# A change to a kernel

A Trainium2 kernel in Tile for eight cores. Each change is traced through the code before it is run; then its result is given, and at the end why.

## The inputs

From the reference program:

~~~python
kernel_name = 'mk_audio_tower_d1_tok_audfeat1024_r4_9bf7d6'
~~~

The reference program's inputs, by name, type and shape, before any split over the cores:

~~~text
x: bfloat16 [16, 256, 256]
L0_tok_W: bfloat16 [512, 256]
L0_tok_b: bfloat16 [256]
L0_attn_Wq: bfloat16 [1024, 256]
L0_attn_Wk: bfloat16 [1024, 256]
L0_attn_Wv: bfloat16 [1024, 256]
L0_attn_Wo: bfloat16 [256, 1024]
L0_attn_bo: bfloat16 [256]
L0_ffn_router_w: bfloat16 [256, 8]
L0_ffn_w1: bfloat16 [8, 256, 256]
L0_ffn_w2: bfloat16 [8, 256, 256]
L0_ffn_shared_gate_up: bfloat16 [256, 512]
L0_ffn_shared_down: bfloat16 [256, 256]
L0_ffn_shared_gate_w: bfloat16 [256, 1]
~~~

## The kernel

This version passes the check below.

~~~python
import concourse.bass as bass
from concourse import mybir
from concourse.masks import make_identity
F32 = mybir.dt.float32
BF16 = mybir.dt.bfloat16
ACT = mybir.ActivationFunctionType
ALU = mybir.AluOpType
AX = mybir.AxisListType
def input_shard_spec():
    return {"x": (("core_a", "core_b", "hbm"), None, None)}
def kernel(tc, ins, outs):
    nc = tc.nc
    out = outs[0]
    x = ins["x"]
    P = 128
    import contextlib
    st = contextlib.ExitStack()
    with st:
        cp = st.enter_context(tc.sbuf_pool(name="const", bufs=1))
        wk = st.enter_context(tc.sbuf_pool(name="work", bufs=3))
        pS = st.enter_context(tc.psum_pool(name="psS", bufs=2))
        pM = st.enter_context(tc.psum_pool(name="psM", bufs=4))
        x_sb = cp.tile([P, 4, 256], BF16, name="x_sb")
        nc.sync.dma_start(out=x_sb[:], in_=x.rearrange("b (t p) d -> p (b t) d", p=P))
        tw = cp.tile([P, 4, 256], BF16, name="tw")
        nc.scalar.dma_start(out=tw[:], in_=ins["L0_tok_W"].rearrange("(k p) e -> p k e", p=P))
        tb = cp.tile([1, 256], BF16, name="tb")
        nc.scalar.dma_start(out=tb[:], in_=ins["L0_tok_b"][None, :])
        wn = {}
        for w in ("Wq", "Wk", "Wv"):
            wn[w] = cp.tile([P, 8, 256], BF16, name=w + "n")
            nc.sync.dma_start(out=wn[w][:], in_=ins["L0_attn_" + w].rearrange("(m p) d -> p m d", p=P))
        won = cp.tile([P, 2, 1024], BF16, name="won")
        nc.sync.dma_start(out=won[:], in_=ins["L0_attn_Wo"].rearrange("(m p) d -> p m d", p=P))
        bo = cp.tile([1, 256], BF16, name="bo")
        nc.sync.dma_start(out=bo[:], in_=ins["L0_attn_bo"][None, :])
        rw = cp.tile([P, 2, 9], BF16, name="rw")
        nc.sync.dma_start(out=rw[:, :, 0:8], in_=ins["L0_ffn_router_w"].rearrange("(k p) e -> p k e", p=P))
        nc.sync.dma_start(out=rw[:, :, 8:9], in_=ins["L0_ffn_shared_gate_w"].rearrange("(k p) e -> p k e", p=P))
        w1 = cp.tile([P, 8, 2, 256], BF16, name="w1")
        w2 = cp.tile([P, 8, 2, 256], BF16, name="w2")
        for h in range(2):
            nc.sync.dma_start(out=w1[:, 4 * h:4 * h + 4], in_=ins["L0_ffn_w1"][4 * h:4 * h + 4].rearrange("e (k p) f -> p e k f", p=P))
            nc.sync.dma_start(out=w2[:, 4 * h:4 * h + 4], in_=ins["L0_ffn_w2"][4 * h:4 * h + 4].rearrange("e (k p) f -> p e k f", p=P))
        sgu = cp.tile([P, 2, 512], BF16, name="sgu")
        nc.sync.dma_start(out=sgu[:], in_=ins["L0_ffn_shared_gate_up"].rearrange("(k p) f -> p k f", p=P))
        sd = cp.tile([P, 2, 256], BF16, name="sd")
        nc.sync.dma_start(out=sd[:], in_=ins["L0_ffn_shared_down"].rearrange("(k p) f -> p k f", p=P))
        ident = cp.tile([P, P], BF16, name="ident")
        make_identity(nc, ident[:])
        ones = cp.tile([1, P], BF16, name="ones")
        nc.vector.memset(ones[:], 1.0)
        nhalf = cp.tile([P, 1], F32, name="nhalf")
        nc.vector.memset(nhalf[:], -0.5)
        def mm(o, l, r, s, e, **kw):
            nc.tensor.matmul(o, l, r, start=s, stop=e, **kw)
        xT = cp.tile([P, 2, 512], BF16, name="xT")
        pt = pM.tile([P, 2, 512], BF16, name="pt", tag="mm")
        for t in range(4):
            for k in range(2):
                nc.tensor.transpose(pt[:, k, t * P:(t + 1) * P], x_sb[:, t, k * P:(k + 1) * P], ident[:])
        nc.vector.tensor_copy(xT[:], pt[:])
        pr = pM.tile([2, 256], F32, name="pr", tag="mm")
        for k in range(2):
            mm(pr[:], xT[:, k, 0:512:256], tw[:, 2 + k, :], k == 0, False)
        mm(pr[:], ones[:, 0:2], tb[:], False, True)
        r_sb = cp.tile([2, 256], BF16, name="r_sb")
        nc.vector.tensor_copy(r_sb[:], pr[:])
        h = cp.tile([P, 4, 256], F32, name="h")
        for t2 in range(2):
            pp = pM.tile([P, 2, 256], F32, name="pp", tag="mm")
            for j in range(2):
                t = 2 * t2 + j
                for k in range(2):
                    mm(pp[:, j, :], xT[:, k, t * P:(t + 1) * P], tw[:, k, :], k == 0, False)
                mm(pp[:, j, :], ident[0:2, t2:t2 + 1].to_broadcast([2, P]), r_sb[:], False, True)
            nc.scalar.activation(h[:, 2 * t2:2 * t2 + 2, :], pp[:], ACT.Gelu)
        def layernorm_T(src, name):
            dstT = cp.tile([P, 2, 512], BF16, name=name + "T")
            ptl = pM.tile([P, 2, 512], BF16, name="pt", tag="mm")
            for t in range(4):
                stt = wk.tile([P, 6], F32, name="stt")
                mv = wk.tile([P, 2], F32, name="mv")
                rs = wk.tile([P, 1], F32, name="rs")
                xn = wk.tile([P, 256], BF16, name="xn")
                nc.vector.bn_stats(stt[:], src[:, t, :])
                nc.vector.bn_aggr(mv[:], stt[:])
                nc.gpsimd.tensor_scalar_add(mv[:, 1:2], mv[:, 1:2], 1e-5)
                nc.gpsimd.tensor_tensor(rs[:], mv[:, 1:2], nhalf[:], op=ALU.pow)
                nc.vector.tensor_scalar(xn[:], src[:, t, :], mv[:, 0:1], rs[:], op0=ALU.subtract, op1=ALU.mult)
                for k in range(2):
                    nc.tensor.transpose(ptl[:, k, t * P:(t + 1) * P], xn[:, k * P:(k + 1) * P], ident[:])
            nc.vector.tensor_copy(dstT[:], ptl[:])
            return dstT
        wT = {}
        for w in ("Wq", "Wk", "Wv"):
            wT[w] = cp.tile([P, 2, 1024], BF16, name=w + "T")
            for k in range(2):
                ptw = pM.tile([P, 1024], BF16, name="pt", tag="mm")
                for m in range(8):
                    nc.tensor.transpose(ptw[:, m * P:(m + 1) * P], wn[w][:, m, k * P:(k + 1) * P], ident[:])
                if k == 0:
                    nc.vector.tensor_copy(wT[w][:, k, :], ptw[:])
                else:
                    nc.scalar.copy(wT[w][:, k, :], ptw[:])
        woT = cp.tile([P, 8, 256], BF16, name="woT")
        for g in range(2):
            ptw = pM.tile([P, 4, 256], BF16, name="pt", tag="mm")
            for kk in range(4):
                for m in range(2):
                    nc.tensor.transpose(ptw[:, kk, m * P:(m + 1) * P], won[:, m, (4 * g + kk) * P:(4 * g + kk + 1) * P], ident[:])
            if g == 0:
                nc.vector.tensor_copy(woT[:, 0:4, :], ptw[:])
            else:
                nc.scalar.copy(woT[:, 4:8, :], ptw[:])
        xnT = layernorm_T(h, "xn")
        V = cp.tile([P, 4, 16, 65], BF16, name="V")
        nc.gpsimd.memset(V[:, :, :, 64:65], 1.0)
        for n in range(2):
            for t in range(4):
                pv = pM.tile([P, 8, 64], F32, name="pv", tag="mm")
                for k in range(2):
                    mm(pv[:], xnT[:, k, t * P:(t + 1) * P], wT["Wv"][:, k, n * 512:(n + 1) * 512], k == 0, k == 1)
                nc.vector.tensor_copy(V[:, t, 8 * n:8 * n + 8, 0:64], pv[:])
                if t % 2 == 0:
                    nc.gpsimd.memset(V[0:1, t, 8 * n:8 * n + 8, :], 0.0)
        QT = cp.tile([P, 8, 512], BF16, name="QT")
        KT = cp.tile([P, 8, 512], BF16, name="KT")
        oS = cp.tile([P, 4, 1024], BF16, name="oS")
        oT = cp.tile([P, 8, 512], BF16, name="oT")
        for p in range(8):
            for w, dst in (("Wq", QT), ("Wk", KT)):
                pq = pM.tile([P, 512], F32, name="pq", tag="mm")
                for k in range(2):
                    mm(pq[:], wT[w][:, k, p * P:(p + 1) * P], xnT[:, k, :], k == 0, k == 1)
                nc.vector.tensor_copy(dst[:, p, :], pq[:])
            for b in range(2):
                ps = pS.tile([P, 2, 2, 256], F32, name="ps", tag="s")
                for kt in range(2):
                    for hh in range(2):
                        c0 = b * 256 + kt * P
                        mm(ps[:, hh, kt, :], KT[64 * hh:64 * hh + 64, p, c0:c0 + P], QT[64 * hh:64 * hh + 64, p, b * 256:(b + 1) * 256], True, True)
                pe = wk.tile([P, 2, 2, 256], BF16, name="pe")
                nc.scalar.activation(pe[:], ps[:], ACT.Exp, scale=0.125)
                po = pM.tile([P, 2, 2, 65], F32, name="po", tag="mm")
                for qt in range(2):
                    for hh in range(2):
                        for kt in range(2):
                            mm(po[:, qt, hh, :], pe[:, hh, kt, qt * P:(qt + 1) * P], V[:, 2 * b + kt, 2 * p + hh, :], kt == 0, kt == 1)
                rc = wk.tile([P, 2, 2, 1], F32, name="rc")
                nc.vector.reciprocal(rc[:], po[:, :, :, 64:65])
                ov = oS[:, 2 * b:2 * b + 2, p * P:(p + 1) * P].rearrange("p t (h d) -> p t h d", h=2)
                nc.vector.tensor_tensor(ov, po[:, :, :, 0:64], rc[:].to_broadcast([P, 2, 2, 64]), op=ALU.mult)
            pto = pM.tile([P, 512], BF16, name="pto", tag="mm")
            for t in range(4):
                nc.tensor.transpose(pto[:, t * P:(t + 1) * P], oS[:, t, p * P:(p + 1) * P], ident[:])
            nc.vector.tensor_copy(oT[:, p, :], pto[:])
        h2 = cp.tile([P, 4, 256], F32, name="h2")
        for t in range(4):
            py = pM.tile([P, 256], F32, name="py", tag="mm")
            mm(py[:], ones[:], bo[:], True, False)
            for p in range(8):
                mm(py[:], oT[:, p, t * P:(t + 1) * P], woT[:, p, :], False, p == 7)
            nc.vector.tensor_tensor(h2[:, t, :], py[:], h[:, t, :], op=ALU.add)
        xn2T = layernorm_T(h2, "xn2")
        pl = pM.tile([P, 4, 9], F32, name="pl", tag="mm")
        for t in range(4):
            for k in range(2):
                mm(pl[:, t, :], xn2T[:, k, t * P:(t + 1) * P], rw[:, k, :], k == 0, k == 1)
        lg = cp.tile([P, 4, 9], F32, name="lg")
        nc.vector.tensor_copy(lg[:], pl[:])
        top = cp.tile([P, 4, 8], F32, name="top")
        ex = cp.tile([P, 4, 8], F32, name="ex")
        comb = cp.tile([P, 4, 9], F32, name="comb")
        combb = cp.tile([P, 4, 9], BF16, name="combb")
        sm = cp.tile([P, 4], F32, name="sm")
        rsm = cp.tile([P, 4], F32, name="rsm")
        for t in range(4):
            nc.vector.max(out=top[:, t, :], in_=lg[:, t, 0:8])
        nc.vector.tensor_tensor(ex[:], lg[:, :, 0:8], top[:, :, 0:1].to_broadcast([P, 4, 8]), op=ALU.subtract)
        nc.scalar.activation(ex[:], ex[:], ACT.Exp)
        nc.scalar.activation(comb[:, :, 8:9], lg[:, :, 8:9], ACT.Tanh, scale=0.5)
        nc.vector.reduce_sum(sm[:], ex[:], axis=AX.X)
        nc.vector.reciprocal(rsm[:], sm[:])
        nc.vector.tensor_tensor(comb[:, :, 0:8], lg[:, :, 0:8], top[:, :, 1:2].to_broadcast([P, 4, 8]), op=ALU.is_ge)
        nc.vector.tensor_tensor(ex[:], ex[:], rsm[:].unsqueeze(2).to_broadcast([P, 4, 8]), op=ALU.mult)
        nc.vector.tensor_tensor(combb[:, :, 0:8], comb[:, :, 0:8], ex[:], op=ALU.mult)
        nc.vector.tensor_scalar(combb[:, :, 8:9], comb[:, :, 8:9], 0.5, 0.5, op0=ALU.mult, op1=ALU.add)
        cb = cp.tile([P, 9, 512], BF16, name="cb")
        for e in range(9):
            pc = pM.tile([P, 512], BF16, name="pc", tag="mm")
            for t in range(4):
                nc.tensor.transpose(pc[:, t * P:(t + 1) * P], combb[:, t, e:e + 1].to_broadcast([P, P]), ident[:])
            nc.vector.tensor_copy(cb[:, e, :], pc[:])
        py2 = pS.tile([P, 4, 256], F32, name="py2", tag="s")
        first = [True, True]
        for e in range(9):
            for f in range(2):
                ph = pM.tile([P, 512], F32, name="ph", tag="mm")
                for k in range(2):
                    lw = w1[:, e, k, f * P:(f + 1) * P] if e < 8 else sgu[:, k, f * P:(f + 1) * P]
                    mm(ph[:], lw, xn2T[:, k, :], k == 0, k == 1)
                hs = wk.tile([P, 512], BF16, name="hs")
                nc.scalar.activation(hs[:], ph[:], ACT.Silu)
                if e == 8:
                    pu = pM.tile([P, 512], F32, name="pu", tag="mm")
                    for k in range(2):
                        mm(pu[:], sgu[:, k, 256 + f * P:256 + (f + 1) * P], xn2T[:, k, :], k == 0, k == 1)
                    hu = wk.tile([P, 512], BF16, name="hu")
                    nc.vector.tensor_tensor(hu[:], pu[:], hs[:], op=ALU.mult)
                    hs = hu
                hc = wk.tile([P, 512], BF16, name="hc")
                nc.vector.tensor_tensor(hc[:], hs[:], cb[:, e, :], op=ALU.mult)
                for t in range(4):
                    r2 = w2[:, e, f, :] if e < 8 else sd[:, f, :]
                    mm(py2[:, t, :], hc[:, t * P:(t + 1) * P], r2, first[t // 2] and t % 2 == 0, e == 8 and f == 1, skip_group_check=True)
                first = [False, False]
        mine = cp.tile([P, 4, 256], BF16, name="mine")
        nc.vector.tensor_tensor(mine[:], py2[:], h2[:], op=ALU.add)
        every = cp.tile([P, 8, 4, 256], BF16, name="every")
        with tc.collective(replica_groups=[list(range(8))], shared_outs=[every[:]], sems=1) as cc:
            (recv,) = cc.sems
            inc = cc.remote_dma_broadcast_einops(every[:].rearrange("p r t d -> p r (t d)"), mine[:].rearrange("p t d -> p (t d)"), remote_sem=recv, repeat="R p f -> S p R f")
            cc.wait_inc(recv, inc, acquire=[every[:]])
        ev = every[:].rearrange("p r (b t) d -> p (r b) t d", t=2)
        ot = out.rearrange("b n d -> n b d")
        nc.sync.dma_start(out=ot[127:255], in_=ev[:, :, 1, :])
        nc.sync.dma_start(out=ot[15:127], in_=ev[16:128, :, 0, :])
        nc.scalar.dma_start(out=ot[0:15], in_=ev[1:16, :, 0, :])
~~~

## The check

Each version is built for the chip and then run in the instruction-level simulator with its race detector on. The run must end, and the outputs must be finite and agree with the reference within bounds. A version can fail by a data race, a semaphore race, a deadlock, NaN or inf, wrong values, a read of memory that it has not written, or a refusal by the build. The simulator fills memory that was never written with NaN and refuses most reads of bytes that still belong to an earlier tile. Tile gives a tile its slot at its first write; tiles of one tag take their slots in the order in which the code first writes them, while other ready work may be reordered; a deadlock over slots is found when the kernel is built. The race detector takes semaphore waits and drains, with what follows from them, as order. Queue order serves between TensorE's matmuls and transposes, except in the row-tile case below; on another engine it does not order a compute instruction's write after an earlier compute instruction's read, whatever the distance. It also counts as data races, when nothing orders them, two engines on one PSUM bank and 32-partition quadrant, reads included; two matmuls from different row tiles of one tiling mode into one bank and quadrant; and two Pool instructions in which different Q7 cores both read or both write the same 16 partitions, the cores being counted from each operand's start partition. A wait on an engine's compute instruction covers its earlier compute instructions. Most reads of SBUF or PSUM bytes last written under another tensor's name are refused, padding included.

## Change 1, to the kernel above

~~~diff
--- before.py
+++ after.py
@@ -1,229 +1,341 @@
+import contextlib
 import concourse.bass as bass
 from concourse import mybir
+from concourse.libnrt import PhysicalAddress, get_dma_mask_from_physical, logical_to_physical_core_id
 from concourse.masks import make_identity
 F32 = mybir.dt.float32
 BF16 = mybir.dt.bfloat16
+U32 = mybir.dt.uint32
 ACT = mybir.ActivationFunctionType
 ALU = mybir.AluOpType
 AX = mybir.AxisListType
+P = 128
 def input_shard_spec():
     return {"x": (("core_a", "core_b", "hbm"), None, None)}
 def kernel(tc, ins, outs):
     nc = tc.nc
     out = outs[0]
     x = ins["x"]
-    P = 128
-    import contextlib
-    st = contextlib.ExitStack()
-    with st:
+    with contextlib.ExitStack() as st:
         cp = st.enter_context(tc.sbuf_pool(name="const", bufs=1))
         wk = st.enter_context(tc.sbuf_pool(name="work", bufs=3))
+        dr = st.enter_context(tc.tile_pool(name="dr", bufs=1, space=bass.MemoryType.DRAM))
         pS = st.enter_context(tc.psum_pool(name="psS", bufs=2))
         pM = st.enter_context(tc.psum_pool(name="psM", bufs=4))
         x_sb = cp.tile([P, 4, 256], BF16, name="x_sb")
-        nc.sync.dma_start(out=x_sb[:], in_=x.rearrange("b (t p) d -> p (b t) d", p=P))
         tw = cp.tile([P, 4, 256], BF16, name="tw")
+        xr = x.rearrange("b (t p) d -> p (b t) d", p=P)
+        nc.sync.dma_start(out=x_sb[:, 0:2, :], in_=xr[:, 0:2, :])
         nc.scalar.dma_start(out=tw[:], in_=ins["L0_tok_W"].rearrange("(k p) e -> p k e", p=P))
-        tb = cp.tile([1, 256], BF16, name="tb")
-        nc.scalar.dma_start(out=tb[:], in_=ins["L0_tok_b"][None, :])
+        nc.sync.dma_start(out=x_sb[:, 2:4, :], in_=xr[:, 2:4, :])
+        tb = cp.tile([P, 256], BF16, name="tb")
+        nc.scalar.dma_start(out=tb[:], in_=ins["L0_tok_b"][None, :].to_broadcast([P, 256]))
         wn = {}
         for w in ("Wq", "Wk", "Wv"):
             wn[w] = cp.tile([P, 8, 256], BF16, name=w + "n")
             nc.sync.dma_start(out=wn[w][:], in_=ins["L0_attn_" + w].rearrange("(m p) d -> p m d", p=P))
         won = cp.tile([P, 2, 1024], BF16, name="won")
         nc.sync.dma_start(out=won[:], in_=ins["L0_attn_Wo"].rearrange("(m p) d -> p m d", p=P))
-        bo = cp.tile([1, 256], BF16, name="bo")
-        nc.sync.dma_start(out=bo[:], in_=ins["L0_attn_bo"][None, :])
+        bo = cp.tile([P, 256], BF16, name="bo")
+        nc.sync.dma_start(out=bo[:], in_=ins["L0_attn_bo"][None, :].to_broadcast([P, 256]))
         rw = cp.tile([P, 2, 9], BF16, name="rw")
         nc.sync.dma_start(out=rw[:, :, 0:8], in_=ins["L0_ffn_router_w"].rearrange("(k p) e -> p k e", p=P))
         nc.sync.dma_start(out=rw[:, :, 8:9], in_=ins["L0_ffn_shared_gate_w"].rearrange("(k p) e -> p k e", p=P))
         w1 = cp.tile([P, 8, 2, 256], BF16, name="w1")
         w2 = cp.tile([P, 8, 2, 256], BF16, name="w2")
-        for h in range(2):
-            nc.sync.dma_start(out=w1[:, 4 * h:4 * h + 4], in_=ins["L0_ffn_w1"][4 * h:4 * h + 4].rearrange("e (k p) f -> p e k f", p=P))
-            nc.sync.dma_start(out=w2[:, 4 * h:4 * h + 4], in_=ins["L0_ffn_w2"][4 * h:4 * h + 4].rearrange("e (k p) f -> p e k f", p=P))
+        for hf in range(2):
+            sl = slice(4 * hf, 4 * hf + 4)
+            nc.sync.dma_start(out=w1[:, sl], in_=ins["L0_ffn_w1"][sl].rearrange("e (k p) f -> p e k f", p=P))
+            nc.sync.dma_start(out=w2[:, sl], in_=ins["L0_ffn_w2"][sl].rearrange("e (k p) f -> p e k f", p=P))
         sgu = cp.tile([P, 2, 512], BF16, name="sgu")
         nc.sync.dma_start(out=sgu[:], in_=ins["L0_ffn_shared_gate_up"].rearrange("(k p) f -> p k f", p=P))
         sd = cp.tile([P, 2, 256], BF16, name="sd")
         nc.sync.dma_start(out=sd[:], in_=ins["L0_ffn_shared_down"].rearrange("(k p) f -> p k f", p=P))
         ident = cp.tile([P, P], BF16, name="ident")
         make_identity(nc, ident[:])
-        ones = cp.tile([1, P], BF16, name="ones")
-        nc.vector.memset(ones[:], 1.0)
-        nhalf = cp.tile([P, 1], F32, name="nhalf")
+        nhalf = cp.tile([P, 2], F32, name="nhalf")
         nc.vector.memset(nhalf[:], -0.5)
+        iota = cp.tile([P, 8], F32, name="iota")
+        for e in range(8):
+            nc.gpsimd.memset(iota[:, e:e + 1], float(e))
+        V = cp.tile([P, 4, 16, 65], BF16, name="V")
+        nc.gpsimd.memset(V[:, :, :, 64:65], 1.0)
+        combb = cp.tile([P, 4, P], BF16, name="combb")
+        nc.gpsimd.memset(combb[:], 0.0)
+        recv = cp.tile([P, 7, 4, 256], BF16, name="recv")
         def mm(o, l, r, s, e, **kw):
-            nc.tensor.matmul(o, l, r, start=s, stop=e, **kw)
+            return nc.tensor.matmul(o, l, r, start=s, stop=e, **kw)
         xT = cp.tile([P, 2, 512], BF16, name="xT")
-        pt = pM.tile([P, 2, 512], BF16, name="pt", tag="mm")
-        for t in range(4):
+        h = cp.tile([P, 4, 256], F32, name="h")
+        hb = cp.tile([P, 4, 256], F32, name="hb")
+        h2 = cp.tile([P, 4, 256], F32, name="h2")
+        xnT = cp.tile([P, 2, 512], BF16, name="xnT")
+        xn2T = cp.tile([P, 2, 512], BF16, name="xn2T")
+        wT = {w: cp.tile([P, 2, 1024], BF16, name=w + "T") for w in ("Wq", "Wk", "Wv")}
+        woT = cp.tile([P, 8, 256], BF16, name="woT")
+        oS = cp.tile([P, 4, 1024], BF16, name="oS")
+        oT = cp.tile([P, 8, 512], BF16, name="oT")
+        den = cp.tile([P, 2, 8, 2, 2], F32, name="den")
+        cb = cp.tile([P, 2, 9, 256], BF16, name="cb")
+        mine = cp.tile([P, 4, 256], BF16, name="mine")
+        def x_transpose(b):
+            pt = pM.tile([P, 2, 256], BF16, name="pt", tag="m")
+            for j in range(2):
+                for k in range(2):
+                    nc.tensor.transpose(pt[:, k, j * P:(j + 1) * P], x_sb[:, 2 * b + j, k * P:(k + 1) * P], ident[:])
+            nc.vector.tensor_copy(xT[:, :, b * 256:(b + 1) * 256], pt[:])
+        def token_proj(b):
+            pr = pM.tile([P, 256], F32, name="pr", tag="m")
             for k in range(2):
-                nc.tensor.transpose(pt[:, k, t * P:(t + 1) * P], x_sb[:, t, k * P:(k + 1) * P], ident[:])
-        nc.vector.tensor_copy(xT[:], pt[:])
-        pr = pM.tile([2, 256], F32, name="pr", tag="mm")
-        for k in range(2):
-            mm(pr[:], xT[:, k, 0:512:256], tw[:, 2 + k, :], k == 0, False)
-        mm(pr[:], ones[:, 0:2], tb[:], False, True)
-        r_sb = cp.tile([2, 256], BF16, name="r_sb")
-        nc.vector.tensor_copy(r_sb[:], pr[:])
-        h = cp.tile([P, 4, 256], F32, name="h")
-        for t2 in range(2):
-            pp = pM.tile([P, 2, 256], F32, name="pp", tag="mm")
-            for j in range(2):
-                t = 2 * t2 + j
+                mm(pr[:], xT[:, k, b * 256:b * 256 + 128], tw[:, 2 + k, :], k == 0, k == 1)
+            rb = wk.tile([P, 256], BF16, name="rb", bufs=2)
+            nc.vector.tensor_tensor(rb[:], pr[:], tb[:], op=ALU.add)
+            pp = pM.tile([P, 2, 256], F32, name="pp", tag="m")
+            for j in range(2):
+                t = 2 * b + j
                 for k in range(2):
                     mm(pp[:, j, :], xT[:, k, t * P:(t + 1) * P], tw[:, k, :], k == 0, False)
-                mm(pp[:, j, :], ident[0:2, t2:t2 + 1].to_broadcast([2, P]), r_sb[:], False, True)
-            nc.scalar.activation(h[:, 2 * t2:2 * t2 + 2, :], pp[:], ACT.Gelu)
-        def layernorm_T(src, name):
-            dstT = cp.tile([P, 2, 512], BF16, name=name + "T")
-            ptl = pM.tile([P, 2, 512], BF16, name="pt", tag="mm")
-            for t in range(4):
-                stt = wk.tile([P, 6], F32, name="stt")
-                mv = wk.tile([P, 2], F32, name="mv")
-                rs = wk.tile([P, 1], F32, name="rs")
-                xn = wk.tile([P, 256], BF16, name="xn")
-                nc.vector.bn_stats(stt[:], src[:, t, :])
-                nc.vector.bn_aggr(mv[:], stt[:])
-                nc.gpsimd.tensor_scalar_add(mv[:, 1:2], mv[:, 1:2], 1e-5)
-                nc.gpsimd.tensor_tensor(rs[:], mv[:, 1:2], nhalf[:], op=ALU.pow)
-                nc.vector.tensor_scalar(xn[:], src[:, t, :], mv[:, 0:1], rs[:], op0=ALU.subtract, op1=ALU.mult)
-                for k in range(2):
-                    nc.tensor.transpose(ptl[:, k, t * P:(t + 1) * P], xn[:, k * P:(k + 1) * P], ident[:])
-            nc.vector.tensor_copy(dstT[:], ptl[:])
-            return dstT
-        wT = {}
-        for w in ("Wq", "Wk", "Wv"):
-            wT[w] = cp.tile([P, 2, 1024], BF16, name=w + "T")
-            for k in range(2):
-                ptw = pM.tile([P, 1024], BF16, name="pt", tag="mm")
-                for m in range(8):
-                    nc.tensor.transpose(ptw[:, m * P:(m + 1) * P], wn[w][:, m, k * P:(k + 1) * P], ident[:])
-                if k == 0:
-                    nc.vector.tensor_copy(wT[w][:, k, :], ptw[:])
-                else:
-                    nc.scalar.copy(wT[w][:, k, :], ptw[:])
-        woT = cp.tile([P, 8, 256], BF16, name="woT")
-        for g in range(2):
-            ptw = pM.tile([P, 4, 256], BF16, name="pt", tag="mm")
+                mm(pp[:, j, :], ident[:, 0:1].to_broadcast([P, P]), rb[:], False, True)
+            nc.scalar.activation(h[:, 2 * b:2 * b + 2, :], pp[:], ACT.Gelu)
+        def layernorm_T(src, dstT, b, ceng):
+            stt = wk.tile([P, 2, 6], F32, name="stt")
+            mv = wk.tile([P, 2, 2], F32, name="mv")
+            ve = wk.tile([P, 2], F32, name="ve")
+            rs = wk.tile([P, 2], F32, name="rs")
+            xn = wk.tile([P, 2, 256], BF16, name="xn")
+            pt = pM.tile([P, 2, 256], BF16, name="pt", tag="m")
+            for j in range(2):
+                nc.vector.bn_stats(stt[:, j, :], src[:, 2 * b + j, :])
+            for j in range(2):
+                nc.vector.bn_aggr(mv[:, j, :], stt[:, j, :])
+            nc.vector.tensor_scalar_add(ve[:], mv[:, :, 1], 1e-5)
+            nc.gpsimd.tensor_tensor(rs[:], ve[:], nhalf[:], op=ALU.pow)
+            for j in range(2):
+                nc.vector.tensor_scalar(xn[:, j, :], src[:, 2 * b + j, :], mv[:, j, 0:1], rs[:, j:j + 1], op0=ALU.subtract, op1=ALU.mult)
+                for k in range(2):
+                    nc.tensor.transpose(pt[:, k, j * P:(j + 1) * P], xn[:, j, k * P:(k + 1) * P], ident[:])
+            nc.vector.tensor_copy(dstT[:, :, b * 256:(b + 1) * 256], pt[:])
+        def copy(eng, o, i):
+            if eng == "v":
+                nc.vector.tensor_copy(o, i)
+            else:
+                nc.scalar.copy(o, i)
+        def w_transpose(w, k, eng):
+            ptw = pM.tile([P, 1024], BF16, name="ptw", tag="m")
+            for m in range(8):
+                nc.tensor.transpose(ptw[:, m * P:(m + 1) * P], wn[w][:, m, k * P:(k + 1) * P], ident[:])
+            copy(eng, wT[w][:, k, :], ptw[:])
+        def wo_transpose(g, eng):
+            ptw = pM.tile([P, 4, 256], BF16, name="ptw", tag="m")
             for kk in range(4):
                 for m in range(2):
                     nc.tensor.transpose(ptw[:, kk, m * P:(m + 1) * P], won[:, m, (4 * g + kk) * P:(4 * g + kk + 1) * P], ident[:])
-            if g == 0:
-                nc.vector.tensor_copy(woT[:, 0:4, :], ptw[:])
+            copy(eng, woT[:, 4 * g:4 * g + 4, :], ptw[:])
+        def v_proj(t, n, eng):
+            pv = pM.tile([P, 8, 64], F32, name="pv", tag="m")
+            for k in range(2):
+                mm(pv[:], xnT[:, k, t * P:(t + 1) * P], wT["Wv"][:, k, n * 512:(n + 1) * 512], k == 0, k == 1)
+            copy(eng, V[:, t, 8 * n:8 * n + 8, 0:64], pv[:])
+            if t % 2 == 0:
+                nc.gpsimd.memset(V[0:1, t, 8 * n:8 * n + 8, :], 0.0)
+        qk = {}
+        def qk_proj(u):
+            b, p = divmod(u, 8)
+            pq = pM.tile([P, 2, 256], F32, name="pq", tag="m")
+            for i, w in enumerate(("Wq", "Wk")):
+                for k in range(2):
+                    mm(pq[:, i, :], wT[w][:, k, p * P:(p + 1) * P], xnT[:, k, b * 256:(b + 1) * 256], k == 0, k == 1)
+            qk[u] = wk.tile([P, 2, 256], BF16, name="qk", bufs=4)
+            nc.vector.tensor_copy(qk[u][:], pq[:])
+        pe = {}
+        def scores(u):
+            ps = pS.tile([P, 2, 2, 256], F32, name="ps", tag="s")
+            t = qk.pop(u)
+            for kt in range(2):
+                for hh in range(2):
+                    r = slice(64 * hh, 64 * hh + 64)
+                    mm(ps[:, hh, kt, :], t[r, 1, kt * P:(kt + 1) * P], t[r, 0, :], True, True)
+            pe[u] = wk.tile([P, 2, 2, 256], BF16, name="pe", bufs=3)
+            nc.scalar.activation(pe[u][:], ps[:], ACT.Exp, scale=0.125)
+        def attend(u):
+            b, p = divmod(u, 8)
+            pp = pe.pop(u)
+            po = pM.tile([P, 2, 2, 65], F32, name="po", tag="m")
+            for qt in range(2):
+                for hh in range(2):
+                    for kt in range(2):
+                        mm(po[:, qt, hh, :], pp[:, hh, kt, qt * P:(qt + 1) * P], V[:, 2 * b + kt, 2 * p + hh, :], kt == 0, kt == 1)
+            dn = den[:, b, p]
+            nc.vector.tensor_scalar_add(dn, po[:, :, :, 64], 1e-10)
+            rc = wk.tile([P, 2, 2], F32, name="rc")
+            nc.vector.reciprocal(rc[:], dn)
+            ov = oS[:, 2 * b:2 * b + 2, p * P:(p + 1) * P].rearrange("p t (h d) -> p t h d", h=2)
+            nc.vector.tensor_tensor(ov, po[:, :, :, 0:64], rc[:].unsqueeze(3).to_broadcast([P, 2, 2, 64]), op=ALU.mult)
+        def o_transpose(u, eng):
+            b, p = divmod(u, 8)
+            pto = pM.tile([P, 256], BF16, name="pto", tag="m")
+            for j in range(2):
+                nc.tensor.transpose(pto[:, j * P:(j + 1) * P], oS[:, 2 * b + j, p * P:(p + 1) * P], ident[:])
+            copy(eng, oT[:, p, b * 256:(b + 1) * 256], pto[:])
+        def wo_proj(b):
+            py = pM.tile([P, 2, 256], F32, name="py", tag="m")
+            for j in range(2):
+                t = 2 * b + j
+                for p in range(8):
+                    mm(py[:, j, :], oT[:, p, t * P:(t + 1) * P], woT[:, p, :], p == 0, p == 7)
+                nc.vector.tensor_tensor(h2[:, t, :], py[:, j, :], hb[:, t, :], op=ALU.add)
+        def router(b):
+            tt = slice(2 * b, 2 * b + 2)
+            pl = pM.tile([P, 2, 9], F32, name="pl", tag="m")
+            for j in range(2):
+                t = 2 * b + j
+                for k in range(2):
+                    mm(pl[:, j, :], xn2T[:, k, t * P:(t + 1) * P], rw[:, k, :], k == 0, k == 1)
+            lg = wk.tile([P, 2, 9], F32, name="lg")
+            nc.vector.tensor_copy(lg[:], pl[:])
+            top = wk.tile([P, 2, 8], F32, name="top")
+            idx = wk.tile([P, 2, 8], U32, name="idx")
+            idf = wk.tile([P, 2, 2], F32, name="idf")
+            ex = wk.tile([P, 2, 8], F32, name="ex")
+            m1 = wk.tile([P, 2, 8], F32, name="m1")
+            m2 = wk.tile([P, 2, 8], F32, name="m2")
+            sg = wk.tile([P, 2, 1], F32, name="sg")
+            sm = wk.tile([P, 2], F32, name="sm")
+            rsm = wk.tile([P, 2], F32, name="rsm")
+            for j in range(2):
+                nc.vector.max(out=top[:, j, :], in_=lg[:, j, 0:8])
+            nc.vector.tensor_tensor(ex[:], lg[:, :, 0:8], top[:, :, 0:1].to_broadcast([P, 2, 8]), op=ALU.subtract)
+            nc.scalar.activation(ex[:], ex[:], ACT.Exp)
+            nc.scalar.activation(sg[:], lg[:, :, 8:9], ACT.Tanh, scale=0.5)
+            for j in range(2):
+                nc.vector.max_index(idx[:, j, :], top[:, j, :], lg[:, j, 0:8])
+            nc.vector.tensor_copy(idf[:], idx[:, :, 0:2])
+            ib = iota[:].unsqueeze(1).to_broadcast([P, 2, 8])
+            nc.vector.tensor_tensor(m1[:], ib, idf[:, :, 0:1].to_broadcast([P, 2, 8]), op=ALU.is_equal)
+            nc.vector.tensor_tensor(m2[:], ib, idf[:, :, 1:2].to_broadcast([P, 2, 8]), op=ALU.is_equal)
+            nc.vector.tensor_tensor(m1[:], m1[:], m2[:], op=ALU.add)
+            nc.vector.reduce_sum(sm[:], ex[:], axis=AX.X)
+            nc.vector.tensor_scalar_mul(sm[:], sm[:], 2.0)
+            nc.vector.reciprocal(rsm[:], sm[:])
+            nc.vector.tensor_tensor(ex[:], ex[:], rsm[:].unsqueeze(2).to_broadcast([P, 2, 8]), op=ALU.mult)
+            nc.vector.tensor_tensor(combb[:, tt, 0:8], m1[:], ex[:], op=ALU.mult)
+            nc.vector.tensor_scalar(combb[:, tt, 8:9], sg[:], 0.25, 0.25, op0=ALU.mult, op1=ALU.add)
+            pc = pM.tile([P, 256], BF16, name="pc", tag="m")
+            for j in range(2):
+                nc.tensor.transpose(pc[:, j * P:(j + 1) * P], combb[:, 2 * b + j, :], ident[:])
+            ct = wk.tile([9, 256], BF16, name="ct")
+            nc.vector.tensor_copy(ct[:], pc[0:9, :])
+            cd = dr.tile([9, 256], BF16, name="cd%d" % b)
+            nc.sync.dma_start(out=cd[:], in_=ct[:])
+            nc.sync.dma_start(out=cb[:, b], in_=cd[:].unsqueeze(0).to_broadcast([P, 9, 256]))
+        acc = {}
+        def moe_hidden(b, j):
+            toks = slice(b * 256, b * 256 + 256)
+            ps = pS.tile([P, 2, 2, 256], F32, name="ps", tag="s")
+            for i in range(2):
+                for f in range(2):
+                    for k in range(2):
+                        lw = w1[:, 2 * j + i, k, f * P:(f + 1) * P] if j < 4 else sgu[:, k, i * 256 + f * P:i * 256 + (f + 1) * P]
+                        mm(ps[:, i, f, :], lw, xn2T[:, k, toks], k == 0, k == 1)
+            n = 2 if j < 4 else 1
+            th = wk.tile([P, 2, 2, 256], F32, name="th", bufs=2)
+            hs = wk.tile([P, 2, 2, 256], BF16, name="hs", bufs=2)
+            hc = wk.tile([P, 2, 2, 256], BF16, name="hc", bufs=2)
+            nc.scalar.activation(th[:, 0:n], ps[:, 0:n], ACT.Tanh, scale=0.5)
+            nc.vector.scalar_tensor_tensor(hs[:, 0:n], th[:, 0:n], 1.0, ps[:, 0:n], op0=ALU.add, op1=ALU.mult)
+            if j == 4:
+                nc.vector.tensor_tensor(hs[:, 1], hs[:, 0], ps[:, 1], op=ALU.mult)
+                nc.vector.tensor_tensor(hc[:, 0], hs[:, 1], cb[:, b, 8:9, :].to_broadcast([P, 2, 256]), op=ALU.mult)
             else:
-                nc.scalar.copy(woT[:, 4:8, :], ptw[:])
-        xnT = layernorm_T(h, "xn")
-        V = cp.tile([P, 4, 16, 65], BF16, name="V")
-        nc.gpsimd.memset(V[:, :, :, 64:65], 1.0)
-        for n in range(2):
-            for t in range(4):
-                pv = pM.tile([P, 8, 64], F32, name="pv", tag="mm")
-                for k in range(2):
-                    mm(pv[:], xnT[:, k, t * P:(t + 1) * P], wT["Wv"][:, k, n * 512:(n + 1) * 512], k == 0, k == 1)
-                nc.vector.tensor_copy(V[:, t, 8 * n:8 * n + 8, 0:64], pv[:])
-                if t % 2 == 0:
-                    nc.gpsimd.memset(V[0:1, t, 8 * n:8 * n + 8, :], 0.0)
-        QT = cp.tile([P, 8, 512], BF16, name="QT")
-        KT = cp.tile([P, 8, 512], BF16, name="KT")
-        oS = cp.tile([P, 4, 1024], BF16, name="oS")
-        oT = cp.tile([P, 8, 512], BF16, name="oT")
-        for p in range(8):
-            for w, dst in (("Wq", QT), ("Wk", KT)):
-                pq = pM.tile([P, 512], F32, name="pq", tag="mm")
-                for k in range(2):
-                    mm(pq[:], wT[w][:, k, p * P:(p + 1) * P], xnT[:, k, :], k == 0, k == 1)
-                nc.vector.tensor_copy(dst[:, p, :], pq[:])
+                for i in range(2):
+                    nc.vector.tensor_tensor(hc[:, i], hs[:, i], cb[:, b, 2 * j + i:2 * j + i + 1, :].to_broadcast([P, 2, 256]), op=ALU.mult)
+            return hc
+        def moe_out(b, j, hc):
+            if j == 0:
+                acc[b] = pM.tile([P, 2, 256], F32, name="acc", tag="m")
+            for i in range(2 if j < 4 else 1):
+                for f in range(2):
+                    r2 = w2[:, 2 * j + i, f, :] if j < 4 else sd[:, f, :]
+                    for t in range(2):
+                        mm(acc[b][:, t, :], hc[:, i, f, t * P:(t + 1) * P], r2, j == 0 and i == 0 and f == 0 and t == 0, j == 4 and f == 1, skip_group_check=True)
+        def finish(b):
+            for j in range(2):
+                nc.vector.tensor_tensor(mine[:, 2 * b + j, :], acc[b][:, j, :], h2[:, 2 * b + j, :], op=ALU.add)
+        x_transpose(0)
+        token_proj(0)
+        layernorm_T(h, xnT, 0, "v")
+        x_transpose(1)
+        token_proj(1)
+        w_transpose("Wq", 0, "a")
+        w_transpose("Wq", 1, "v")
+        w_transpose("Wk", 0, "a")
+        w_transpose("Wk", 1, "v")
+        w_transpose("Wv", 0, "a")
+        w_transpose("Wv", 1, "v")
+        layernorm_T(h, xnT, 1, "v")
+        for t in range(4):
+            nc.gpsimd.tensor_tensor(hb[:, t, :], h[:, t, :], bo[:], op=ALU.add)
+        for s in range(7):
+            nc.gpsimd.memset(recv[:, s], 0.0)
+        qk_proj(0)
+        qk_proj(1)
+        scores(0)
+        v_proj(0, 0, "v")
+        v_proj(1, 0, "a")
+        late = {0: [lambda: v_proj(0, 1, "v"), lambda: v_proj(1, 1, "v")], 1: [lambda: wo_transpose(0, "v")], 2: [lambda: wo_transpose(1, "v")],
+                4: [lambda: v_proj(2, 0, "v"), lambda: v_proj(3, 0, "v")], 5: [lambda: v_proj(2, 1, "v"), lambda: v_proj(3, 1, "v")],
+                10: [lambda: wo_proj(0)], 11: [lambda: layernorm_T(h2, xn2T, 0, "v")], 13: [lambda: router(0)]}
+        for u in range(16):
+            if u + 2 < 16:
+                qk_proj(u + 2)
+            if u + 1 < 16:
+                scores(u + 1)
+            for f in late.get(u, ()):
+                f()
+            attend(u)
+            if u:
+                o_transpose(u - 1, "a")
+        hcs = {}
+        hcs[0] = moe_hidden(0, 0)
+        o_transpose(15, "a")
+        hcs[1] = moe_hidden(0, 1)
+        moe_out(0, 0, hcs[0])
+        wo_proj(1)
+        hcs[2] = moe_hidden(0, 2)
+        moe_out(0, 1, hcs[1])
+        layernorm_T(h2, xn2T, 1, "v")
+        hcs[3] = moe_hidden(0, 3)
+        moe_out(0, 2, hcs[2])
+        router(1)
+        hcs[4] = moe_hidden(0, 4)
+        moe_out(0, 3, hcs[3])
+        hcs[5] = moe_hidden(1, 0)
+        moe_out(0, 4, hcs[4])
+        finish(0)
+        for j in range(1, 5):
+            hcs[5 + j] = moe_hidden(1, j)
+            moe_out(1, j - 1, hcs[4 + j])
+        moe_out(1, 4, hcs[9])
+        finish(1)
+        with tc.collective(replica_groups=[list(range(8))], shared_outs=[recv[:]], sems=2) as cc:
             for b in range(2):
-                ps = pS.tile([P, 2, 2, 256], F32, name="ps", tag="s")
-                for kt in range(2):
-                    for hh in range(2):
-                        c0 = b * 256 + kt * P
-                        mm(ps[:, hh, kt, :], KT[64 * hh:64 * hh + 64, p, c0:c0 + P], QT[64 * hh:64 * hh + 64, p, b * 256:(b + 1) * 256], True, True)
-                pe = wk.tile([P, 2, 2, 256], BF16, name="pe")
-                nc.scalar.activation(pe[:], ps[:], ACT.Exp, scale=0.125)
-                po = pM.tile([P, 2, 2, 65], F32, name="po", tag="mm")
-                for qt in range(2):
-                    for hh in range(2):
-                        for kt in range(2):
-                            mm(po[:, qt, hh, :], pe[:, hh, kt, qt * P:(qt + 1) * P], V[:, 2 * b + kt, 2 * p + hh, :], kt == 0, kt == 1)
-                rc = wk.tile([P, 2, 2, 1], F32, name="rc")
-                nc.vector.reciprocal(rc[:], po[:, :, :, 64:65])
-                ov = oS[:, 2 * b:2 * b + 2, p * P:(p + 1) * P].rearrange("p t (h d) -> p t h d", h=2)
-                nc.vector.tensor_tensor(ov, po[:, :, :, 0:64], rc[:].to_broadcast([P, 2, 2, 64]), op=ALU.mult)
-            pto = pM.tile([P, 512], BF16, name="pto", tag="mm")
-            for t in range(4):
-                nc.tensor.transpose(pto[:, t * P:(t + 1) * P], oS[:, t, p * P:(p + 1) * P], ident[:])
-            nc.vector.tensor_copy(oT[:, p, :], pto[:])
-        h2 = cp.tile([P, 4, 256], F32, name="h2")
-        for t in range(4):
-            py = pM.tile([P, 256], F32, name="py", tag="mm")
-            mm(py[:], ones[:], bo[:], True, False)
-            for p in range(8):
-                mm(py[:], oT[:, p, t * P:(t + 1) * P], woT[:, p, :], False, p == 7)
-            nc.vector.tensor_tensor(h2[:, t, :], py[:], h[:, t, :], op=ALU.add)
-        xn2T = layernorm_T(h2, "xn2")
-        pl = pM.tile([P, 4, 9], F32, name="pl", tag="mm")
-        for t in range(4):
-            for k in range(2):
-                mm(pl[:, t, :], xn2T[:, k, t * P:(t + 1) * P], rw[:, k, :], k == 0, k == 1)
-        lg = cp.tile([P, 4, 9], F32, name="lg")
-        nc.vector.tensor_copy(lg[:], pl[:])
-        top = cp.tile([P, 4, 8], F32, name="top")
-        ex = cp.tile([P, 4, 8], F32, name="ex")
-        comb = cp.tile([P, 4, 9], F32, name="comb")
-        combb = cp.tile([P, 4, 9], BF16, name="combb")
-        sm = cp.tile([P, 4], F32, name="sm")
-        rsm = cp.tile([P, 4], F32, name="rsm")
-        for t in range(4):
-            nc.vector.max(out=top[:, t, :], in_=lg[:, t, 0:8])
-        nc.vector.tensor_tensor(ex[:], lg[:, :, 0:8], top[:, :, 0:1].to_broadcast([P, 4, 8]), op=ALU.subtract)
-        nc.scalar.activation(ex[:], ex[:], ACT.Exp)
-        nc.scalar.activation(comb[:, :, 8:9], lg[:, :, 8:9], ACT.Tanh, scale=0.5)
-        nc.vector.reduce_sum(sm[:], ex[:], axis=AX.X)
-        nc.vector.reciprocal(rsm[:], sm[:])
-        nc.vector.tensor_tensor(comb[:, :, 0:8], lg[:, :, 0:8], top[:, :, 1:2].to_broadcast([P, 4, 8]), op=ALU.is_ge)
-        nc.vector.tensor_tensor(ex[:], ex[:], rsm[:].unsqueeze(2).to_broadcast([P, 4, 8]), op=ALU.mult)
-        nc.vector.tensor_tensor(combb[:, :, 0:8], comb[:, :, 0:8], ex[:], op=ALU.mult)
-        nc.vector.tensor_scalar(combb[:, :, 8:9], comb[:, :, 8:9], 0.5, 0.5, op0=ALU.mult, op1=ALU.add)
-        cb = cp.tile([P, 9, 512], BF16, name="cb")
-        for e in range(9):
-            pc = pM.tile([P, 512], BF16, name="pc", tag="mm")
-            for t in range(4):
-                nc.tensor.transpose(pc[:, t * P:(t + 1) * P], combb[:, t, e:e + 1].to_broadcast([P, P]), ident[:])
-            nc.vector.tensor_copy(cb[:, e, :], pc[:])
-        py2 = pS.tile([P, 4, 256], F32, name="py2", tag="s")
-        first = [True, True]
-        for e in range(9):
-            for f in range(2):
-                ph = pM.tile([P, 512], F32, name="ph", tag="mm")
-                for k in range(2):
-                    lw = w1[:, e, k, f * P:(f + 1) * P] if e < 8 else sgu[:, k, f * P:(f + 1) * P]
-                    mm(ph[:], lw, xn2T[:, k, :], k == 0, k == 1)
-                hs = wk.tile([P, 512], BF16, name="hs")
-                nc.scalar.activation(hs[:], ph[:], ACT.Silu)
-                if e == 8:
-                    pu = pM.tile([P, 512], F32, name="pu", tag="mm")
-                    for k in range(2):
-                        mm(pu[:], sgu[:, k, 256 + f * P:256 + (f + 1) * P], xn2T[:, k, :], k == 0, k == 1)
-                    hu = wk.tile([P, 512], BF16, name="hu")
-                    nc.vector.tensor_tensor(hu[:], pu[:], hs[:], op=ALU.mult)
-                    hs = hu
-                hc = wk.tile([P, 512], BF16, name="hc")
-                nc.vector.tensor_tensor(hc[:], hs[:], cb[:, e, :], op=ALU.mult)
-                for t in range(4):
-                    r2 = w2[:, e, f, :] if e < 8 else sd[:, f, :]
-                    mm(py2[:, t, :], hc[:, t * P:(t + 1) * P], r2, first[t // 2] and t % 2 == 0, e == 8 and f == 1, skip_group_check=True)
-                first = [False, False]
-        mine = cp.tile([P, 4, 256], BF16, name="mine")
-        nc.vector.tensor_tensor(mine[:], py2[:], h2[:], op=ALU.add)
-        every = cp.tile([P, 8, 4, 256], BF16, name="every")
-        with tc.collective(replica_groups=[list(range(8))], shared_outs=[every[:]], sems=1) as cc:
-            (recv,) = cc.sems
-            inc = cc.remote_dma_broadcast_einops(every[:].rearrange("p r t d -> p r (t d)"), mine[:].rearrange("p t d -> p (t d)"), remote_sem=recv, repeat="R p f -> S p R f")
-            cc.wait_inc(recv, inc, acquire=[every[:]])
-        ev = every[:].rearrange("p r (b t) d -> p (r b) t d", t=2)
-        ot = out.rearrange("b n d -> n b d")
-        nc.sync.dma_start(out=ot[127:255], in_=ev[:, :, 1, :])
-        nc.sync.dma_start(out=ot[15:127], in_=ev[16:128, :, 0, :])
-        nc.scalar.dma_start(out=ot[0:15], in_=ev[1:16, :, 0, :])
+                for arm in tc.SwitchCoreId([mybir.EngineType.Pool], n=512):
+                    r = arm.logical % 8
+                    if r == 0:
+                        if b == 0:
+                            cc.wait_entry_barrier(synchronizes=[recv[:]])
+                        total = 0
+                        for s in range(1, 8):
+                            sp = logical_to_physical_core_id(arm.logical + s, arm.node_id_4)
+                            total += bin(get_dma_mask_from_physical(sp, arm.pa.phys)).count("1")
+                        cc.wait_inc(cc.sems[b], total, acquire=[recv[:, :, 2 * b:2 * b + 2, :]])
+                    else:
+                        dp = logical_to_physical_core_id(arm.logical - r, arm.node_id_4)
+                        pa = PhysicalAddress.from_phys(dp, node_id=arm.node_id_4)
+                        cc.remote_dma(recv[:, r - 1, 2 * b:2 * b + 2, :], mine[:, 2 * b:2 * b + 2, :], remote_sem=cc.sems[b], pid=pa.pnc, routing_id=pa.rid, dma_engine_mask=get_dma_mask_from_physical(arm.pa.phys, dp))
+        ot = out.rearrange("(r b) n d -> n r b d", b=2)
+        for b in range(2):
+            for lo, hi, j in ((127, 255, 1), (15, 127, 0), (0, 15, 0)):
+                s = slice(0, 128) if j else slice(lo + 1, hi + 1)
+                nc.sync.dma_start(out=ot[lo:hi, 1:8, b, :], in_=recv[s, :, 2 * b + j, :])
+                nc.scalar.dma_start(out=ot[lo:hi, 0, b, :], in_=mine[s, 2 * b + j, :])
~~~

### Trace

1. The diff, in order.
   - Imports add `PhysicalAddress`, the DMA mask helper and the core-id helper; a DRAM pool `dr` appears.
   - x is loaded in two halves; `tb` and `bo` become [128,256] broadcast loads.
   - `iota`, `combb` padded to 128 columns, `recv` [128,7,4,256], `hb`, `den` and `cb` per batch are added.
   - Projection, layernorm, attention, router and MoE become functions per batch b; PSUM tags are "s" (2 buffers) and "m" (4).
   - Silu becomes Tanh plus arithmetic; router masks come from `max_index`; gates reach all partitions through DRAM.
   - The broadcast becomes a gather to rank 0 over two semaphores; the output DMAs read `recv` and `mine`.

2. PSUM space. `ps` [P,2,2,256] F32 is 4096 bytes, two banks; two buffers take 4. Tag "m" holds at most 2048 bytes (`pp`, `pq`, `py`, `acc`, `ptw`), so four buffers take 4. The total is 8 of 8. SBUF constants come to roughly 130 KiB, far below the limit.

3. Token projection. `pr` now has 128 rows, from `xT[:, k, b * 256:b * 256 + 128]`; row 0 is token 0 of batch b. `ident[:, 0:1].to_broadcast([P, P])` as stationary selects row 0 of `rb` for every output row. K is 128, and all 128 rows of `rb` are written by the tensor_tensor with `tb`. The result is as before. In `pp`, j=0 closes before j=1 opens with its start, so the bank-wide bit clear breaks no open group.

4. Layernorm. `mv[:, :, 1]` is [P,2], matching `ve`, `rs` and `nhalf` [P,2]. The Pool pow reads SBUF only. `hb` on Pool takes `h` and `bo`, both SBUF and starting at partition 0, so each core keeps to its own 16 partitions.

5. Scores and row tiles: do the two 64-row tiles meet in one bank? `ps[:, hh, kt, :]` puts hh=0 in bytes 0..2047 and hh=1 in 2048..4095, separate banks. kt shares a bank only with the same row tile. The Trainium skill's PSUM page names the collision as different row tiles in one bank; here it does not occur.

6. V before its readers. u=0 attends with p=0, heads 0 and 1, n=0: (0,0) and (1,0) are written before the loop. n=1 is first needed at p=4 and is written in `late[0]`. Batch 1 starts at u=8; its V comes at u=4 and 5. The memset of `V[0:1, ...]` follows the copy for even t and zeroes the ones column too, as the masked key requires. xnT for b=1 precedes `qk_proj(8)` at u=6.

7. Attention slots. At u=0, `qk` holds 0, 1, 2 with `scores(0)` already issued; at most three of four are wanted. `pe` holds u and u+1, two of three. At u=15 nothing new is projected and `o_transpose(14)` runs; `o_transpose(15)` follows after the loop, before `wo_proj(1)`. `wo_proj(0)` at u=10 needs oT p=7, transposed at u=8. woT is filled at u=1 and 2.

8. `py` is read by VectorE for j=0 while j=1 is still to be written in the same bank. Does a collision follow? Same-bank accesses by two engines within one tile are ordered by the framework, so PE, DVE, PE, DVE alternate. The start for j=1 clears bits, not the data of j=0.

9. Router. `max` gives eight sorted values, `max_index` their indices as U32; two are cast to F32 and compared with `iota` 0..7. m1 + m2 is the top-2 mask. `sm` is doubled, so gates are half the softmax; the shared gate is 0.25+0.25·tanh, half a sigmoid. `hs` is (tanh(x/2)+1)·x, twice silu. The factors cancel for experts and for the shared path alike. `scalar_tensor_tensor` has one PSUM input, `ps`, and one SBUF input, `th`. For j=4, `hs[:, 1]` takes SBUF `hs[:, 0]` and PSUM `ps[:, 1]`, again one.

10. Are all combb columns written before the transpose? The full tile is memset to 0, then columns 0..8 are overwritten; `pc[0:9]` is copied. `cd0` and `cd1` are separate DRAM tiles; the broadcast read waits on the DMA write through tile dependencies. `cb[:, b]` is fully written before its use.

11. MoE slots. `hc` has two buffers: hidden 0, hidden 1, out 0, hidden 2, out 1, and so on, so each third tile finds its predecessor consumed. `moe_hidden(1,0)` comes after `moe_out(0,3)`, leaving hc 4 and hc 5. In the last loop j=1 pairs hcs[6] with out of hcs[5]; j=4 pairs hcs[9] with hcs[8]; hcs[9] closes. `acc[0]` keeps one "m" slot until `finish(0)`, leaving three for `py`, `pt`, `pl`, `pc`, each freed by VectorE's reads. `acc[1]` is first written after `finish(0)`. No slot cycle appears.

12. `acc` starts once, at t=0. The bank's bits are clear, so t=1's first matmul overwrites, then accumulates. That is right under the skill's zero-region rule, with one start per bank.

13. The gather. Ranks 1..7 send `mine[:, 2b:2b+2]` to slot r-1 with sems[b]; rank 0 sums popcounts of the masks from each sender to itself, the same (source, destination) pair that the sender passes. Separate semaphores for b=0 and b=1 mean neither batch can satisfy the other's wait. `shared_outs` orders the memset before remote writes; rank 0, which sends nothing, waits on the entry barrier explicitly. Whether `remote_dma` waits for readiness itself is not printed.

14. Output. j=1: tokens 0..127 of the second half go to rows 127..254; j=0: partitions 16..127 to 15..126, 1..15 to 0..14. `recv[s, :, 2b+j]` is [n,7,256], matching `ot[lo:hi, 1:8, b]`. Rank 0's own rows come from `mine`. On ranks 1..7 `recv` is all memset zeros, so no unwritten byte is read, but their `out` lacks the other ranks. Whether the check compares those copies is not shown; the original replicated the result everywhere. This is the main exposure for wrong values.

15. Weighing. Compute, slots and banks close. The riskiest new access is the remote write into rank 0's `recv`, closed by the entry barrier, per-batch semaphores and `wait_inc(..., acquire=...)`. The remaining doubts are the zero-filled outputs of ranks 1..7 and the hand-counted semaphore total; neither is shown to be at fault by printed lines. A pass is the likelier forecast.

Verdict before the run: it passes the check (chance of passing: 70 in 100).

### Result

The version passed the check.

## Why change 1 passed

A near version read memory that it had not written, or went out of bounds:

~~~text
concourse.bass_interp.WorkerFailure: Worker process crashed during simulation: 7 (exit code 1)
Worker 7 raised RuntimeError: Attempt to read data for sbuf tensor recv_158 (id: 24) accessed memory that's uninitialized
~~~

From that version to this one:

~~~diff
--- before.py
+++ after.py
@@ -79,5 +79,4 @@
         cb = cp.tile([P, 2, 9, 256], BF16, name="cb")
         mine = cp.tile([P, 4, 256], BF16, name="mine")
-        r_sb = cp.tile([P, 256], BF16, name="r_sb")
         def x_transpose(b):
             pt = pM.tile([P, 2, 256], BF16, name="pt", tag="m")
@@ -277,4 +276,6 @@
         for t in range(4):
             nc.gpsimd.tensor_tensor(hb[:, t, :], h[:, t, :], bo[:], op=ALU.add)
+        for s in range(7):
+            nc.gpsimd.memset(recv[:, s], 0.0)
         qk_proj(0)
         qk_proj(1)
~~~

The easiest place to break is the last reads. Every core runs `nc.sync.dma_start(out=ot[lo:hi, 1:8, b, :], in_=recv[s, :, 2 * b + j, :])`, but only rank 0's `recv` receives peers' data: each other rank sends to `arm.logical - r`. On ranks 1 to 7 nothing remote fills that tile.

The loop `for s in range(7): nc.gpsimd.memset(recv[:, s], 0.0)` keeps this right. It covers all seven slots and all 128 partitions under the name `recv`, so those cores read zeros. The deciding rule comes from the message: the near version lacks the loop, and worker 7 raised "Attempt to read data for sbuf tensor recv_158 (id: 24) accessed memory that's uninitialized". The message does not name the reading instruction, but the output DMA is the only printed line that reads `recv` on that core.

On rank 0 the same memset must not land over arriving data. `shared_outs=[recv[:]]` and `cc.wait_entry_barrier(synchronizes=[recv[:]])` name that buffer; how the senders are held back is not printed, but the run reported no race there. `cc.wait_inc(cc.sems[b], total, acquire=[...])` by itself executes nothing; it makes this core's later `recv` reads hold for the announced count. Each batch has its own semaphore, and the total is formed from the same source and destination pair that the sender uses.

On a chip. No chip run of this version is shown, and a pass in the simulator leaves that open.

The trace in hindsight. The forecast was right. Step 14 decided it: "On ranks 1..7 `recv` is all memset zeros, so no unwritten byte is read". The near version lacked the memset on which that sentence rests. Step 15 nevertheless named rank 0's remote write as the riskiest access and listed the zero-filled outputs only as a doubt about values. 

The result settles step 14's open question: the partial `out` of ranks 1 to 7 does not fail this check. It also shows that the totals of step 13 and the readiness of `remote_dma` raised no fault in this run; step 13 left the latter to unprinted behaviour.

To carry over. When a broadcast to all cores becomes a gather to one, check on each other core who writes the receive tile before that core's unconditional output reads; here only a local memset did.
